# A change to a kernel

A Trainium2 kernel in raw Bass. Each change is traced through the code before it is run; then its result is given, and at the end why.

## The inputs

The reference program's inputs, by name, type and shape:

~~~text
L0_attn_x: float32 [8, 512, 128]
L0_attn_wq_w: float32 [128, 128]
L0_attn_wq_b: float32 [128]
L0_attn_wk_w: float32 [128, 128]
L0_attn_wk_b: float32 [128]
L0_attn_wv_w: float32 [128, 128]
L0_attn_wv_b: float32 [128]
L0_ffn_w1_w: float32 [512, 128]
L0_ffn_w1_s: float32 [512]
L0_ffn_w2_w: float32 [512, 128]
L0_ffn_w2_s: float32 [512]
L0_ffn_h1_w: float32 [512, 512]
L0_ffn_h1_s: float32 [512]
L0_ffn_h2_w: float32 [512, 512]
L0_ffn_h2_s: float32 [512]
L0_ffn_w3_w: float32 [128, 512]
L0_ffn_w3_s: float32 [128]
L1_attn_Wq: float32 [128, 128]
L1_attn_Wk: float32 [128, 128]
L1_attn_Wv: float32 [128, 128]
L1_attn_Wo: float32 [128, 128]
L1_ffn_w_gate: float32 [352, 128]
L1_ffn_w_up: float32 [352, 128]
L1_ffn_w_down: float32 [128, 352]
L2_attn_norm_w: float32 [128]
L2_attn_Wq: float32 [128, 128]
L2_attn_bq: float32 [128]
L2_attn_Wk: float32 [128, 128]
L2_attn_bk: float32 [128]
L2_attn_Wv: float32 [128, 128]
L2_attn_bv: float32 [128]
L2_attn_Wo: float32 [128, 128]
L2_attn_bo: float32 [128]
L2_ffn_wqkv: float32 [2, 128, 1536]
L2_ffn_q_scale: float32 [2, 64]
L2_ffn_k_scale: float32 [2, 64]
L2_ffn_wo: float32 [2, 512, 128]
L2_ffn_ln_g: float32 [2, 128]
L2_ffn_ln_b: float32 [2, 128]
L2_ffn_w1: float32 [2, 128, 682]
L2_ffn_b1: float32 [2, 682]
L2_ffn_w2: float32 [2, 341, 128]
L2_ffn_b2: float32 [2, 128]
L3_attn_Wk: float32 [32, 128]
L3_attn_Wv: float32 [32, 128]
L3_attn_Wq: float32 [32, 128]
L3_attn_Wo: float32 [128, 32]
L3_attn_ckw: float32 [32, 4]
L3_attn_ckb: float32 [32]
L3_attn_cvw: float32 [32, 4]
L3_attn_cvb: float32 [32]
L3_attn_cqw: float32 [32, 4]
L3_attn_cqb: float32 [32]
L3_attn_mW1: float32 [32, 32]
L3_attn_mW2: float32 [32, 32]
L3_attn_aW: float32 [32, 128]
L3_attn_ab: float32 [32]
L3_attn_eW: float32 [32, 128]
L3_attn_eb: float32 [32]
L3_attn_tW: float32 [32, 128]
L3_attn_tb: float32 [32]
L3_attn_norm_g: float32 [128]
L3_attn_gW: float32 [128, 128]
L3_attn_gb: float32 [128]
L3_ffn_w12: float32 [8, 512, 128]
L3_ffn_w3: float32 [8, 128, 256]
L3_ffn_gate_w: float32 [8, 128]
~~~

## The kernel

This version passes the check below. Parts that the changes do not touch are left out, as marked.

~~~python
from contextlib import ExitStack
import numpy as np
import concourse.bass as bass
from concourse import mybir
F32 = mybir.dt.float32
BF16 = mybir.dt.bfloat16
U32 = mybir.dt.uint32
U16 = mybir.dt.uint16
ALU = mybir.AluOpType
ACT = mybir.ActivationFunctionType
AX = mybir.AxisListType
P = 128
BATCH, T, D = 8, 512, 128
NT = T // P
H, HD = 16, 8
NG = H // 4
# ... lines 17 to 20 left out
INNER, LH, LD, WIN, HID2 = 512, 8, 64, 64, 341
# ... lines 22 to 28 left out
class Chain:
    def __init__(self, eng, sem):
        self.eng, self.sem, self.n = eng, sem, 0
# ... lines 32 to 37 left out
    def do(self, ins):
        self.tick(ins)
        self.wait()
class Kit:
    def __init__(self, nc, ctx):
        self.nc = nc
        self.pool = [ctx.enter_context(nc.semaphore(f"sig{i}")) for i in range(POOL)]
        self.saved = ctx.enter_context(nc.semaphore("parts_saved"))
        self.spread = [ctx.enter_context(nc.semaphore(f"quad_spread{g}")) for g in range(NG)]
        self.factor_stored = ctx.enter_context(nc.semaphore("factor_stored"))
        self.late_landed = ctx.enter_context(nc.semaphore("late_landed"))
        first = self.pool[0].num
        assert [s.num for s in self.pool + [self.saved] + self.spread + [self.factor_stored]] == list(
            range(first, first + POOL + NG + 2))
    def clear(self, spread=False, factor=True):
        first = self.pool[0].num
        self.nc.vector.sem_clear(range(first, first + (POOL + NG + 1 + factor if spread else POOL)))
        self.nc.all_engine_barrier()
NAMED = {}
def sbuf(nc, ctx, name, shape, dt=F32):
    NAMED[name] = NAMED.get(name, 0) + 1
    if NAMED[name] > 1:
        name = f"{name}_{NAMED[name]}"
    return ctx.enter_context(nc.sbuf_tensor(name, shape, dt))
def keep_busy(nc, K, bank, n):
    for _ in range(n):
        nc.tensor.matmul(K.ps[:, bank, :], K.identb[:, :], K.filler[:, :], start=True, stop=True)
def fp4_blocks(nc, ch, V, Q, a, acc, sc, rs, npart, n):
    nb = n // BLK
    blocks = lambda x: x.rearrange("p (b k) -> p b k", k=BLK)
    spread = lambda x: x.unsqueeze(2).to_broadcast([npart, nb, BLK])
    A = a[0:npart, 0:n]
    C = acc[0:npart, 0:n]
    s, r = sc[0:npart, 0:nb], rs[0:npart, 0:nb]
    ch.do(nc.vector.tensor_reduce(s, blocks(V), AX.X, ALU.max, apply_absolute_value=True))
# ... lines 73 to 92 left out
    for _ in fp4_blocks(nc, ch, values, q[:, :, :].rearrange("p c d -> p (c d)"), *scr, P, 9 * D):
# ... lines 94 to 106 left out
def fp4_scratch(nc, ctx, n, values=None):
# ... lines 108 to 110 left out
def prepare(nc, K, layer, beside=None, then=None, save=None):
    (vec, var_ready, rstd_ready, xn_ready, turned, xnT_ready, xr_ready, xr_turned, xrT_ready, projected,
     first, left, parts_ready, shifted) = K.pool[38:52]
# ... lines 114 to 118 left out
        then = then(shifted)
    bq = K.b2_q[:, 0:1] if rms else None
    bk = K.b2_k[:, 0:1] if rms else None
    with ExitStack() as tmp:
        rest = sbuf(nc, tmp, "rest", [P, 2, T])
        parts = K.parts
        srcT = K.xrT if rms else sbuf(nc, tmp, "prep_xnT", [P, T])
        with nc.Block() as block:
            @block.sync
            def _(sp):
                if save:
                    sp.dma_start(*save).then_inc(K.factor_stored, 16)
                for m in range(2):
                    sp.wait_ge(parts_ready, m + 1)
                    sp.dma_start(K.parts_d[m].rearrange("i p t -> p i t"),
                                 parts[:, m, :, :]).then_inc(K.saved, 16)
                if save:
                    sp.wait_ge(K.factor_stored, 16)
            @block.vector
            def _(dve):
# ... lines 139 to 157 left out
                normed = K.y if rms else K.xn
# ... lines 159 to 190 left out
            def _(pool):
                n = 2 * NT if rms else NT
                pool.wait_ge(var_ready, n // NT)
                nc.gpsimd.tensor_tensor(K.rstd[:, 0:n], K.var[:, 0:n], K.neghalf[:, 0:n],
                                        ALU.pow).then_inc(rstd_ready, 1)
                if then:
                    then[3](pool)
            @block.tensor
            def _(pe):
                keep_busy(nc, K, 3, 13)
                if rms:
                    for t in range(NT):
                        pe.wait_ge(xr_ready, t + 1)
                        nc.tensor.transpose(K.ps[:, 7, t * P:(t + 1) * P], K.xr[:, t, :],
                                            K.ident[:, :]).then_inc(xr_turned, 1)
                for t in range(NT):
                    pe.wait_ge(xn_ready, t + 1)
                    nc.tensor.transpose(K.ps[:, 6, t * P:(t + 1) * P], (K.y if rms else K.xn)[:, t, :],
                                        K.ident[:, :]).then_inc(turned, 1)
# ... lines 210 to 232 left out
            def _(act):
# ... lines 234 to 238 left out
                else:
                    act.wait_ge(turned, NT)
                    nc.scalar.activation(srcT[:, :], K.ps[:, 6, :], ACT.Identity).then_inc(xnT_ready, 1)
                for m, b in enumerate((bq, bk)):
                    act.wait_ge(projected, m + 1)
                    nc.scalar.activation(parts[:, m, 0, :], K.ps[:, 4 + m, :], ACT.Identity,
                                         bias=0.0 if b is None else b).then_inc(first, 1)
                if not rms:
                    beside.run(beside.on_scalar, -22)
                for m in range(2):
                    act.wait_ge(left, m + 1)
                    nc.scalar.activation(parts[:, m, 1, :], rest[:, m, :], ACT.Identity).then_inc(first, 1)
                if not rms:
                    beside.run(beside.on_scalar, -20)
                if then:
                    then[1](act)
def spread_loads(nc, K, engine, queries=True, keys=True, groups=range(NG)):
    engine.wait_ge(K.saved, 32)
# ... lines 257 to 264 stand in the diff
                engine.dma_start(K.qs[rows, heads, :],
                                 part(0)[i].unsqueeze(0).to_broadcast([3, HD, 4, T])).then_inc(K.spread[g], 16)
            if keys:
                engine.dma_start(K.ks[rows, heads, :], part(1)).then_inc(K.spread[g], 16)
class Beside:
    BEFORE = 0
# ... lines 271 to 275 left out
    MASKED_BY_TENSOR = 4 * NG
# ... lines 277 to 280 left out
    def run(self, work, step=1 << 20):
        while self.due.setdefault(id(work), -(1 << 10)) <= step:
            self.due[id(work)] = next(work, 1 << 30)
    def start(self, nc):
        self.due, self.started = {}, True
        self.on_tensor, self.on_scalar = self.tensor(nc.tensor), self.scalar(nc.scalar)
        self.on_vector, self.on_gpsimd = self.vector(nc.vector), self.gpsimd(nc.gpsimd)
        return self
def attention(nc, K, causal, wo=None, bo=None, combine=True, beside=None, after_store=False,
# ... lines 290 to 300 left out
    PER = len(items)
# ... lines 302 to 306 left out
    def at_step(s):
        g, i = divmod(s, 8)
        first = [PER * g + n for n in range(by_step[i], by_step[i + 1])] if 0 <= g < NG else []
# ... lines 310 to 317 left out
        _, maxima, second, _, _ = at_step(s)
# ... lines 319 to 322 left out
    with ExitStack() as tmp:
# ... lines 324 to 326 left out
        oT = sbuf(nc, tmp, "oT", [P, 2, T])
        rden = sbuf(nc, tmp, "rden", [P, NT, 4])
        with nc.Block() as block:
            @block.tensor
            def _(pe):
                def bank_read(*use):
                    if place[use] >= 3:
                        kind, n = uses[place[use] - 3]
                        pe.wait_ge(exped if kind == "second" else lo_ready, n + 1)
                def first_scores(n):
# ... lines 337 to 343 stand in the diff
                        mm = nc.tensor.matmul(K.ps[:, b, i * keys:(i + 1) * keys],
                                              K.qs[0:72, 4 * g + j, t * P:(t + 1) * P], K.ks[0:72, 4 * g + j, 0:keys],
                                              start=(i == 0), stop=not causal)
                    if causal:
                        n_heads = len(heads)
                        diagonal = K.ps[:, b, 0:n_heads * keys].rearrange("p (j k) -> p j k", k=keys)[:, :, keys - P:keys]
# ... lines 350 to 353 left out
                def second_scores(m):
# ... lines 355 to 360 left out
                    on_tensor = causal and m // 4 >= beside.MASKED_BY_TENSOR
# ... lines 362 to 368 left out
                for s in range(STEPS):
                    first, maxima, second, weigh, back = at_step(s)
                    for g in maxima:
# ... lines 372 to 376 left out
                        mm.then_inc(turned, 1)
# ... lines 378 to 386 left out
                    for n, m in zip((first + [None, None])[0:2], (second + [None, None])[0:2]):
                        if n is not None:
                            first_scores(n)
                            if causal and beside.FILLERS_FROM <= s < LAG:
                                keep_busy(nc, K, 3, 2 if waits_first and n == first[0] and s else 1)
# ... lines 392 to 482 left out
            def _(pool):
                if causal:
                    for q in range(4 * NG):
                        k = q % NT
                        beside.run(beside.on_gpsimd, LAG + 2 * q)
                        if q >= beside.MASKED_BY_TENSOR:
                            continue
                        pool.wait_ge(exped, 4 * (q + 1))
                        diagonal = probs[:, 4 * (q % QUADS):4 * (q % QUADS) + 4, k * P:(k + 1) * P]
                        nc.gpsimd.affine_select(diagonal, diagonal, [[0, 4], [1, P]], ALU.is_ge, 0.0, base=0,
                                                channel_multiplier=-1).then_inc(masked, 1)
                beside.run(beside.on_gpsimd)
            @block.vector
            def _(dve):
# ... lines 497 to 502 left out
                for s in range(-beside.BEFORE, STEPS):
                    first, maxima, _, _, back = at_step(s)
# ... lines 505 to 518 left out
                    for i, n in enumerate(first):
                        g, (t, heads) = n // PER, items[n % PER]
                        h, keys = 4 * g + heads[0], (t + 1) * P if causal else T
# ... lines 522 to 545 left out
        K.clear(spread=True)
class TernaryFfn(Beside):
# ... lines 548 to 550 left out
    def __init__(self, nc, K, ctx):
        self.nc, self.K = nc, K
        self.hid, self.gelu_done, self.out_done, self.g_in, self.g_ready, self.tanh_done = K.pool[24:30]
        self.h = K.region
        self.g = sbuf(nc, ctx, "hid_b", [P, 4, T])
        self.gate, self.half = K.g[:, :, :], self.g[:, 0, :].rearrange("p (t d) -> p t d", t=NT)
    def tensor(self, pe):
        nc, K = self.nc, self.K
        for layer, (w, src) in enumerate(((K.w0_h1, self.h), (K.w0_h2, self.g))):
# ... lines 560 to 579 left out
        nc, K = self.nc, self.K
        for layer, (s, dst) in enumerate(((K.s0_h1, self.g), (K.s0_h2, self.h))):
# ... lines 582 to 591 left out
        nc, K = self.nc, self.K
# ... lines 593 to 608 left out
    def __init__(self, nc, K, ctx, early):
        self.nc, self.K = nc, K
        (self.vec, self.xq_ready, self.turned, self.xqT_ready, self.projected, self.silu_done, self.h_done,
         self.hq_ready, self.hturned, self.hT_ready, self.down, self.g_ready) = K.pool[24:36]
        self.tanh_done = K.pool[36]
        self.xq = early[:, 0, :].rearrange("p (t d) -> p t d", t=NT)
        flat = K.region[:, :, :].rearrange("p c t -> p (c t)")
        self.xqT = flat[:, 3 * T:4 * T]
        self.h = flat[:, 0:NT * I1].rearrange("p (t i) -> p t i", t=NT)
        self.hT = sbuf(nc, ctx, "h1T", [P, 3, T])
        self.scr = fp4_scratch(nc, ctx, NT * I1, self.hT[:, :, :].rearrange("p c t -> p (c t)"))
        self.half, self.gate = [self.hT[:, i, :].rearrange("p (t d) -> p t d", t=NT) for i in range(2)]
    def tensor(self, pe):
        nc, K = self.nc, self.K
# ... lines 623 to 659 left out
        nc, K = self.nc, self.K
# ... lines 661 to 677 left out
        nc, K = self.nc, self.K
        ch = Chain(dve, self.vec)
        step = -self.BEFORE
        yield step
        for _ in fp4_blocks(nc, ch, K.xn[:, :, :].rearrange("p t d -> p (t d)"),
                            self.xq[:, :, :].rearrange("p t d -> p (t d)"), *self.scr, P, NT * D):
# ... lines 684 to 695 left out
        for _ in fp4_blocks(nc, ch, flat, flat, *self.scr, P, NT * I1):
# ... lines 697 to 704 left out
    def __init__(self, nc, K, early):
        self.nc, self.K = nc, K
        (self.vec, self.up, self.silu_done, self.hid_ready, self.out_done, self.used, self.gate_projected,
         self.gate_read, self.normed) = K.pool[52:60] + K.pool[61:62]
        self.a = early[:, 1:3, :]
        self.h = early[:, 3:7, :].rearrange("p (e c) t -> p e c t", c=2)
        self.late = range(E3 - len(self.DOWN), E3)
# ... lines 712 to 717 left out
        nc, K = self.nc, self.K
# ... lines 719 to 755 left out
        nc, K = self.nc, self.K
# ... lines 757 to 763 left out
        nc, K = self.nc, self.K
        ch = Chain(dve, self.vec)
# ... lines 766 to 798 left out
        nc, K = self.nc, self.K
# ... lines 800 to 803 left out
class AllLateExperts(LateExperts):
    UP, HID = range(2 * (E3 - NOW)), range(2 * (E3 - NOW))
    DOWN = ADD = range(E3 - NOW)
    def __init__(self, nc, K, early):
        super().__init__(nc, K, early)
        self.y_done, self.f_ready = K.pool[62:64]
    def scalar(self, act):
        yield from super().scalar(act)
        nc, K = self.nc, self.K
# ... lines 813 to 816 left out
        nc, K = self.nc, self.K
# ... lines 818 to 820 left out
class MiddleExpert(Beside):
# ... lines 822 to 824 left out
    def __init__(self, nc, K, slots):
        self.nc, self.K = nc, K
        self.h, self.gate, self.value = slots[0:2], slots[2], slots[3]
        (self.up, self.read, self.silu_done, self.hid_ready, self.out_done, self.scaled, self.used) = K.pool[17:24]
    def tensor(self, pe):
        nc, K = self.nc, self.K
# ... lines 831 to 849 left out
        nc, K = self.nc, self.K
# ... lines 851 to 866 left out
        nc, K = self.nc, self.K
# ... lines 868 to 883 left out
class TailExpert(Beside):
# ... lines 885 to 889 left out
    def __init__(self, nc, K, slots):
        self.nc, self.K = nc, K
        self.slots = slots
        (self.up, self.out_done, self.y_halved, self.vec, self.tanh_done, self.hid_ready, self.used,
         self.multiplied, self.added, self.f_ready) = K.pool[62:72]
    def tensor(self, pe):
        nc, K = self.nc, self.K
# ... lines 897 to 915 left out
        nc, K = self.nc, self.K
# ... lines 917 to 927 left out
        nc, K = self.nc, self.K
        ch = Chain(dve, self.vec)
# ... lines 930 to 948 left out
        nc, K = self.nc, self.K
# ... lines 950 to 960 left out
    while any(d is not None for d in due):
# ... lines 962 to 964 left out
class Fp4ThenExperts(Fp4Ffn):
# ... lines 966 to 968 left out
    def __init__(self, nc, K, ctx, early):
        super().__init__(nc, K, ctx, early)
        self.experts = LateExperts(nc, K, early)
        parts = K.parts[:, :, :, :].rearrange("p m i t -> p (m i t)").bitcast(F32)
        slots = [parts[:, i * T:(i + 1) * T] for i in range(3)] + [self.xqT]
        self.middle, self.tail = MiddleExpert(nc, K, slots), TailExpert(nc, K, slots)
        self.middle.h_done, self.middle.first_added = self.h_done, self.experts.used
        self.tail.middle_scaled, self.tail.middle_used = self.middle.scaled, self.middle.used
        self.tail.factor_normed, self.tail.ffn = self.experts.normed, self
        self.bank_used = self.tail.used, 1
# ... lines 979 to 987 left out
def last_experts(nc, K):
    with ExitStack() as tmp:
        work = AllLateExperts(nc, K, sbuf(nc, tmp, "early", [P, 7, T])).start(nc)
        with nc.Block() as block:
            @block.tensor
            def _(pe):
                work.run(work.on_tensor)
            @block.scalar
            def _(act):
                work.run(work.on_scalar)
            @block.vector
            def _(dve):
                work.run(work.on_vector)
            @block.gpsimd
            def _(pool):
                work.run(work.on_gpsimd)
            @block.sync
            def _(sp):
                sp.wait_ge(work.f_ready, 1)
# ... lines 1007 to 1013 stand in the diff
        act.wait_ge(turned, turns)
        nc.scalar.activation(K.shT[0:64, :], K.ps[0:64, bank, :], ACT.Identity).then_inc(shifted, 1)
    def vector(dve):
        nc.vector.memset(K.shT[64:128, 0:1], 0.0)
        dve.wait_ge(turned, turns)
        nc.vector.tensor_copy(K.shT[64:128, 1:T], K.ps[64:128, bank, 0:T - 1]).then_inc(shifted, 1)
    return scalar, vector
def local_qkv(nc, K, ctx, shifted):
    (projected, squared, v_copied, summed, clipped, rn_ready, rotated, q_scaled, k_scaled,
     qk_turned, copied, vec, added, k_added) = K.pool[0:14]
# ... lines 1024 to 1032 left out
    def tensor(pe, banks_free):
# ... lines 1034 to 1043 left out
        def turn(t):
            for m in range(2):
                pe.wait_ge((q_scaled, k_scaled)[m], t + 1)
                if t:
                    pe.wait_ge(copied, 2 * t - 1 + m)
# ... lines 1049 to 1065 left out
    def scalar(act):
        def copy(t):
            act.wait_ge(qk_turned, 2 * t + 1)
            nc.scalar.activation(K.qT[:, :, t * P:(t + 1) * P],
                                 K.ps[:, 6, :].rearrange("p (h t) -> p h t", t=P),
                                 ACT.Identity).then_inc(copied, 1)
# ... lines 1072 to 1089 left out
    def vector(dve):
        ch = Chain(dve, vec)
        for t in range(NT):
# ... lines 1093 to 1106 left out
            for m, (cos, sin) in enumerate(((K.cosq, K.sinq), (K.cosk, K.sink))):
                src = K.ps[:, b + m, :].rearrange("p (h two d) -> p h two d", two=2, d=LD // 2)
# ... lines 1109 to 1140 left out
def local_attention(nc, K, L):
# ... lines 1142 to 1145 left out
    with ExitStack() as tmp:
# ... lines 1147 to 1151 left out
        with nc.Block() as block:
            if L == 0:
                @block.sync
                def _(sp):
                    spread_loads(nc, K, sp)
            @block.tensor
            def _(pe):
# ... lines 1159 to 1175 left out
                def turn(w):
# ... lines 1177 to 1180 left out
                    first = blocks(u)[0]
# ... lines 1182 to 1230 left out
            def _(dve):
# ... lines 1232 to 1245 left out
                def copy(w):
                    p, u = divmod(w, 2)
                    first, n = blocks(u)
# ... lines 1249 to 1304 left out
            def _(pool):
                nc.gpsimd.memset(probs[:, :, :, :, 0:64], 0.0).then_inc(zeroed, 1)
                for w in range(UNITS):
                    pool.wait_ge(inverted, w + 1)
                    x = probs[:, w % RING, :, :, 64:256].rearrange("p e t k -> p (e t) k")
                    nc.gpsimd.tensor_tensor(
                        x, x, inv[:, w % 2, :, :].rearrange("p e t -> p (e t)").unsqueeze(2).to_broadcast([P, 4, SPAN]),
                        ALU.mult).then_inc(scaled, 1)
                if L:
                    next_power(nc, K, pool)
# ... lines 1315 to 1320 left out
        self.nc, self.K, self.L = nc, K, L
# ... lines 1322 to 1333 left out
        nc, K, L = self.nc, self.K, self.L
# ... lines 1335 to 1372 left out
        nc, K, L = self.nc, self.K, self.L
        self.shift_dve(dve)
        ch = Chain(dve, self.vec)
# ... lines 1376 to 1404 left out
        nc, K = self.nc, self.K
# ... lines 1406 to 1410 left out
        nc, K, L = self.nc, self.K, self.L
# ... lines 1412 to 1424 left out
class GluThenQkv(Glu):
    KEEPS_BUSY = False
    LAST_FILLERS = 3, 7
    MASKED_BY_TENSOR = 8
# ... lines 1429 to 1434 left out
    def __init__(self, nc, K, ctx):
        super().__init__(nc, K, ctx, 0, False)
        (self.turned2, self.shifted2, self.qk_done, self.v_done, self.squared, self.summed, self.rn_done, self.rotated,
         self.added, self.q_scaled, self.k_scaled, self.qk_turned, self.copied, self.v_copied, self.vec2,
         self.clipped) = K.pool[38:54]
        self.k_added, self.late_added, self.late_scaled = K.pool[54:57]
        self.sq = self.gl
        self.rot = [self.hn[:, :, :].rearrange("p t d -> p (t d)"), self.hnT[:, :]]
        self.qk = [[self.hid[:, 0, :], self.hid[:, 1, :]], [self.hid[:, 2, :], self.hid[:, 3, :]]]
        self.ssq = sbuf(nc, ctx, "ssq2", [P, 2, 2, LH])
        self.rn = sbuf(nc, ctx, "rn2", [P, 2, 2, LH])
        self.shift2 = copy_shifted(nc, K, self.turned2, self.shifted2, 7)
# ... lines 1447 to 1450 left out
        nc, K = self.nc, self.K
# ... lines 1452 to 1493 left out
        nc, K = self.nc, self.K
# ... lines 1495 to 1514 left out
    def vector(self, dve):
        yield from super().vector(dve)
        nc, K = self.nc, self.K
        ch = Chain(dve, self.vec2)
        heads = lambda x: x.rearrange("p (h d) -> p h d", d=LD)
        yield self.Y_STEP
        self.shift2[1](dve)
        for step, t, i in self.steps(2, 3, 4, 5, 6):
# ... lines 1523 to 1551 left out
            else:
                m = i - 3
                cos, sin = ((K.cosq, K.sinq), (K.cosk, K.sink))[m]
# ... lines 1555 to 1562 left out
                src = K.ps[:, b[m], :].rearrange("p (h two d) -> p h two d", two=2, d=LD // 2)
# ... lines 1564 to 1572 left out
    def gpsimd(self, pool):
        yield from super().gpsimd(pool)
        nc, K = self.nc, self.K
        for step, t, i in self.steps(2, 4, 5, 6):
# ... lines 1577 to 1590 left out
            elif i == 6:
                pool.wait_ge(self.rn_done, t + 1)
                pool.wait_ge(self.k_added, t + 1)
                x = self.qk[t % 2][1].rearrange("p (h d) -> p h d", d=LD)
                nc.gpsimd.tensor_tensor(x, x, self.rn[:, t % 2, 1, :].unsqueeze(2).to_broadcast([P, LH, LD]),
                                        ALU.mult).then_inc(self.k_scaled, 1)
            else:
# ... lines 1598 to 1604 stand in the diff
        ch.tick(nc.vector.bn_stats(K.stats[:, t, :], K.xn[:, t, :]))
    ch.wait()
    for t in range(NT):
        ch.tick(nc.vector.bn_aggr(K.mv[:, t, :], K.stats[:, t, :]))
    ch.wait()
# ... lines 1610 to 1617 stand in the diff
    nc.gpsimd.tensor_tensor(K.rstd[:, 0:NT], K.var[:, 0:NT], K.neghalf[:, 0:NT], ALU.pow).then_inc(rstd_ready, 1)
# ... lines 1619 to 1631 stand in the diff
    def tensor(self, pe):
        nc, K = self.nc, self.K
        yield self.TURN
        for t in range(NT):
            mm = nc.tensor.transpose(K.ps[:, 4, t * P:(t + 1) * P], K.xr[:, t, :], K.ident[:, :])
        mm.then_inc(self.turned, 1)
# ... lines 1638 to 1649 left out
        for c in range(4):
            yield self.GATES[c]
            b = 2 * (c % 2)
            if c == 0:
                pe.wait_ge(self.added, NT)
                if self.gate_landed:
                    pe.wait_ge(self.gate_landed, 32)
            if c >= 2:
                pe.wait_ge(self.h_ready, c - 1)
# ... lines 1659 to 1661 left out
    def scalar(self, act):
        nc, K = self.nc, self.K
        yield self.TURN
        act.wait_ge(self.turned, 1)
# ... lines 1666 to 1668 left out
        for m in range(2):
            act.wait_ge(self.qk_turned, m + 1)
            nc.scalar.activation(K.parts[:, m, 0, :], K.ps[:, 4 + m, :], ACT.Identity).then_inc(self.first, 1)
        for m in range(2):
            yield self.SECOND[m]
            act.wait_ge(self.left, m + 1)
            nc.scalar.activation(K.parts[:, m, 1, :], self.rest[:, m, :], ACT.Identity).then_inc(self.first, 1)
        for c in range(4):
            yield self.GATES[c]
            act.wait_ge(self.gate_up, c + 1)
            if c >= 2:
                act.wait_ge(self.h_ready, c - 1)
            nc.scalar.activation(self.a[:, c % 2, :], K.ps[:, 2 * (c % 2), :], ACT.Silu,
                                 scale=K.s0_1[:, c:c + 1]).then_inc(self.silu_done, 1)
    def vector(self, dve):
        nc, K = self.nc, self.K
        ch = Chain(dve, self.vec)
        heads = lambda a: a.rearrange("p (h d) -> p h d", d=HD)
        for t in range(NT):
# ... lines 1688 to 1690 left out
            nc.vector.tensor_tensor(K.v32[:, t, :, 0:HD], heads(K.ps[:, t, 2 * D:3 * D]),
                                    heads(K.b0_qkv[:, 2 * D:3 * D]), ALU.add).then_inc(self.added, 1)
        yield self.ROTATE
        ch.wait()
        for t in range(NT):
            x4 = self.qk[:, t, :].rearrange("p (m i two h) -> p m i two h", two=2, i=HD // 2, h=H)
            y4 = self.part[:, t, :].rearrange("p (m i two h) -> p m i two h", two=2, i=HD // 2, h=H)
            for e in range(2):
                sin = K.rope_sin[:, t, e, :].unsqueeze(1).unsqueeze(3).to_broadcast([P, 2, HD // 2, H])
                ch.tick(nc.vector.tensor_tensor(y4[:, :, :, e, :], x4[:, :, :, 1 - e, :], sin, ALU.mult))
        ch.wait()
        for t in range(NT):
            cos = K.rope_cos[:, t, :].unsqueeze(1).unsqueeze(3).to_broadcast([P, 2, HD, H])
# ... lines 1704 to 1714 left out
        for step, gate, i in works:
            yield step
            if gate:
                dve.wait_ge(self.silu_done, i + 1)
                nc.vector.scalar_tensor_tensor(K.region[:, i, :], K.ps[:, 2 * (i % 2) + 1, :], K.s0_2[:, i:i + 1],
                                               self.a[:, i % 2, :], ALU.mult, ALU.mult).then_inc(self.h_ready, 1)
            else:
                dve.wait_ge(self.first, 3 + i)
                nc.vector.tensor_tensor(K.parts[:, i, 2, :], self.rest[:, i, :], K.parts[:, i, 1, :],
                                        ALU.subtract).then_inc(self.parts_ready, 1)
    def store_parts(self, sp):
        for m in range(2):
            sp.wait_ge(self.parts_ready, m + 1)
            sp.dma_start(self.K.parts_d[m].rearrange("i p t -> p i t"),
                         self.K.parts[:, m, :, :]).then_inc(self.K.saved, 16)
class LastGlu(Glu):
# ... lines 1731 to 1733 left out
    def __init__(self, nc, K, ctx):
        super().__init__(nc, K, ctx, 1, True)
        self.back_bank, self.turn_bank, self.up_banks = 6, 7, [(6, 7), (2, 3)]
class GatedNorm(Beside):
    GATE, NORM = 20, 24
    def __init__(self, nc, K, glu):
        self.nc, self.K, self.glu = nc, K, glu
        self.silu_done, self.vec, self.var_ready, self.rstd_ready, self.xn_ready, self.turned, self.evac = K.pool[0:7]
    def tensor(self, pe):
        nc, K = self.nc, self.K
# ... lines 1744 to 1748 left out
        mm.then_inc(self.turned, 1)
    def scalar(self, act):
        nc, K = self.nc, self.K
# ... lines 1752 to 1755 left out
        act.wait_ge(self.turned, 1)
        nc.scalar.activation(K.xnT[:, :], K.ps[:, 7, :], ACT.Identity).then_inc(self.evac, 1)
    def vector(self, dve):
        nc, K = self.nc, self.K
        ch = Chain(dve, self.vec)
# ... lines 1761 to 1770 left out
        nc.vector.tensor_scalar(K.var[:, 0:NT], K.mv[:, :, 1], EPS_LN, None, ALU.add).then_inc(self.var_ready, 1)
        yield self.NORM
        dve.wait_ge(self.rstd_ready, 1)
        for t in range(NT):
            nc.vector.tensor_scalar(K.y[:, t, :], K.x[:, t, :], K.mv[:, t, 0:1], K.rstd[:, t:t + 1],
                                    ALU.subtract, ALU.mult).then_inc(self.xn_ready, 1)
    def gpsimd(self, pool):
        nc, K = self.nc, self.K
        yield self.GATE
# ... lines 1780 to 1814 stand in the diff
        glu = LastGlu(nc, K, tmp).start(nc)
        norm = GatedNorm(nc, K, glu).start(nc)
        nxt = NextQkv(nc, K, tmp, gate_landed).start(nc)
        STEPS = 30
        with nc.Block() as block:
            @block.tensor
            def _(pe):
                for s in range(STEPS):
                    if s == glu.UP_STEP + 2:
                        pe.wait_ge(nxt.added, NT)
                    glu.run(glu.on_tensor, s)
                    norm.run(norm.on_tensor, s)
                    nxt.run(nxt.on_tensor, s)
                keep_busy(nc, K, 6, 8)
            @block.scalar
            def _(act):
                for s in range(STEPS):
                    glu.run(glu.on_scalar, s)
                    norm.run(norm.on_scalar, s)
                    nxt.run(nxt.on_scalar, s)
            @block.vector
            def _(dve):
                for s in range(STEPS):
                    glu.run(glu.on_vector, s)
                    norm.run(norm.on_vector, s)
                    nxt.run(nxt.on_vector, s)
            @block.gpsimd
            def _(pool):
                for s in range(STEPS):
                    glu.run(glu.on_gpsimd, s)
                    norm.run(norm.on_gpsimd, s)
            @block.sync
            def _(sp):
                for i, (dst, src) in enumerate(K.w0_loads):
                    sp.dma_start(dst, src).then_inc(gate_landed if i < 2 else reloaded, 16)
                nxt.store_parts(sp)
                spread_loads(nc, K, sp, groups=(0,))
                sp.wait_ge(gate_landed, 32)
                sp.wait_ge(reloaded, 16 * (len(K.w0_loads) - 2))
# ... lines 1854 to 2030 left out
            def _(sp):
                sp.dma_start(K.x_d[b, :, :].rearrange("(t p) d -> p t d", p=P), K.x[:, :, :]).then_inc(stored, 16)
                spread_loads(nc, K, sp, groups=range(1, NG))
                sp.wait_ge(stored, 48)
        K.clear()
def rope_tables():
    theta = (np.float32(10000.0) ** (-2.0 * np.arange(HD // 2, dtype=np.float32) / HD)).astype(np.float32)
    ang = np.outer(np.arange(T, dtype=np.float32), theta).astype(np.float32).astype(np.float64)
    cos = np.repeat(np.cos(ang), 2, axis=1).astype(np.float32)
    sin = np.stack([-np.sin(ang), np.sin(ang)], axis=1).astype(np.float32)
    return (np.ascontiguousarray(cos.reshape(NT, P, HD).transpose(1, 0, 2)),
            np.ascontiguousarray(sin.reshape(NT, P, 2, HD // 2).transpose(1, 0, 2, 3)))
def xpos_tables():
# ... lines 2044 to 2053 left out
    tabs = np.stack([8 * np.cos(fr) * sc, 8 * np.sin(fr) * sc * sign, np.cos(fr) / sc, np.sin(fr) / sc * sign])
    return np.ascontiguousarray(tabs.reshape(4, NT, P, LD).transpose(2, 0, 1, 3).astype(np.float32))
def masks():
# ... lines 2057 to 2061 left out
    return np.concatenate([np.eye(P, dtype=np.float32), mq, mq.T, band0, band, band], axis=1)
def build_kernel(nc, A, out):
    NAMED.clear()
    with ExitStack() as ctx:
        K = Kit(nc, ctx)
        K.ps = ctx.enter_context(nc.psum_tensor("banks", [P, 8, 512], F32))
# ... lines 2068 to 2074 stand in the diff
            return sbuf(nc, c, name, shape, dt)
        K.ident = sb("ident", [P, P])
        K.neghalf = sb("neghalf", [P, 2 * NT * LH])
        K.stats = sb("stats", [P, NT, 6])
        K.mv = sb("mv", [P, NT, 2])
        K.var = sb("var", [P, 2 * NT])
        K.rstd = sb("rstd", [P, 2 * NT])
        with ExitStack() as loop:
            batch_loop(nc, K, loop, A, out)
        with ExitStack() as mem:
            memory(nc, K, mem, A, out)
def batch_loop(nc, K, ctx, A, out):
    def sb(name, shape, dt=F32):
# ... lines 2088 to 2094 stand in the diff
        t = sb(name + "_s", shape)
        ap = src.partition_broadcast(P) if bc else src
# ... lines 2097 to 2114 stand in the diff
    K.w_down = sb("w_down", [P, 3, D])
    K.w2_q, K.w2_k, K.w2_v, K.w2_ao = [whole(n) for n in ("w2_q", "w2_k", "w2_v", "w2_ao")]
    K.b2_q, K.b2_k = whole("b2_q"), whole("b2_k")
    K.rmsw_col = whole("rmsw_col", A["rmsw"].unsqueeze(1))
    K.b2_v, K.b2_ao, K.rmsw = [whole(n, bc=True) for n in ("b2_v", "b2_ao", "rmsw")]
    K.w2_qkv, K.w2_o, K.w2_up, K.w2_down, K.b2_up, K.b2_down, K.ln2_g, K.ln2_b = [], [], [], [], [], [], [], []
    for L in range(2):
# ... lines 2122 to 2130 left out
        late.append((w[:, 0:2, :], A[f"w2_down{L}"][0:2 * P, :].rearrange("(c p) d -> p c d", p=P)))
        late.append((w[0:n, 2, :], A[f"w2_down{L}"][2 * P:HID2, :]))
        K.w2_down.append(w)
    K.w3_up, K.w3_down, K.w3_gate, K.w3_kvq, K.w3_aet, K.w3_g = [
        whole(n) for n in ("w3_up", "w3_down", "w3_gate", "w3_kvq", "w3_aet", "w3_g")]
# ... lines 2136 to 2143 stand in the diff
    K.x, K.xn, K.att, K.g = [sb(n, [P, NT, D]) for n in ("x", "xn", "att", "g")]
    K.v32 = sb("v32", [P, NT, H, 32])
    K.xnT, K.pb, K.y_experts = sb("xnT", [P, T]), sb("pb", [P, NT, E3]), sb("y_experts", [P, NT, D])
    K.late_v = late_v + [K.xnT[:, :]]
    K.identb = sb("identb", [P, P], BF16)
    K.filler = sb("filler", [P, T], BF16)
    K.mask_q = sb("mask_q", [P, P], BF16)
# ... lines 2151 to 2200 stand in the diff
            @block.vector
            def _(dve):
# ... lines 2203 to 2232 stand in the diff
        with ExitStack() as prep:
            K.parts = sbuf(nc, prep, "parts", [P, 2, 3, T], BF16)
            probs = sbuf(nc, prep, "early", [P, 12, T])
            ffn = Fp4ThenExperts(nc, K, prep, probs).start(nc)
            prepare(nc, K, 1, beside=ffn)
            attention(nc, K, True, K.w1_o, beside=ffn, waits_first=10, probs=probs)
# ... lines 2239 to 2257 left out
def memory(nc, K, ctx, A, out):
    def sb(name, shape, dt=F32):
        return sbuf(nc, ctx, name, shape, dt)
    G, J, R = 2, 4, 4
# ... lines 2262 to 2270 left out
        sb(n, [P, G, T]) for n in ("om_s", "et_s", "E_all", "impulse", "A_all", "B_all")]
# ... lines 2272 to 2275 left out
    W, S, Wd, Sd, WS = [sb(n, [P, 2, G, 32]) for n in ("W", "S", "W_decayed", "S_decayed", "S_share")]
# ... lines 2277 to 2280 left out
    sg_f, sg_t, sg_r, h_t, dp_f, z_sq, hr, hra, hrb, ds, dst = [
        sb(n, [P, P]) for n in ("sg_f", "sg_t", "sg_r", "h_tok", "dp", "dz_sq", "hr", "hr_a", "hr_b",
                                "ds", "ds_part")]
# ... lines 2284 to 2295 left out
    sq, part = v_in, k_in[:, :, :].rearrange("p n (j d) -> p n j d", d=D)
    ss, rstd = sb("out_ss", [P, 2, J]), sb("out_rstd", [P, 2, J])
# ... lines 2298 to 2300 left out
    block = np.ascontiguousarray(np.kron(np.eye(J, dtype=np.float32), np.ones((32, CH), np.float32)).reshape(P, 1, J, CH))
    consts = [(blocks[:, :, :, :], nc.inline_tensor(block, name="blocks_c").ap())]
# ... lines 2303 to 2312 left out
    at = lambda t, c: t[:, :, c * CH:(c + 1) * CH]
# ... lines 2314 to 2323 left out
        def _(sp):
            sp.wait_ge(K.factor_stored, 16)
    K.clear()
    with nc.Block() as block:
# ... lines 2328 to 2345 left out
        def _(act):
            for m, dst_ in enumerate((k_in, v_in, q_f)):
                src = K.kvq_d[:, 32 * m:32 * m + 32, :].rearrange("(g j) p t -> j p g t", j=J)
# ... lines 2349 to 2867 left out
    for L in range(2):
# ... lines 2869 to 2901 left out
    A = {n[3:]: nc.dram_tensor(n, a.shape, mybir.dt.from_np(a.dtype), kind="ExternalInput").ap()
         for n, a in arrays.items()}
# ... lines 2904 to 2907 left out
~~~

## The check

Each version is built for the chip and then run in the instruction-level simulator with its race detector on. The run must end, and the outputs must be finite and agree with the reference within bounds. A version can fail by a data race, a semaphore race, a deadlock, NaN or inf, wrong values, a read of memory that it has not written, or a refusal by the build. The simulator fills memory that was never written with NaN and refuses most reads of bytes that still belong to an earlier tile.

## Change 1, to the kernel above

~~~diff
--- before.py
+++ after.py
@@ -257,8 +257,6 @@
     for g in groups:
         heads = slice(4 * g, 4 * g + 4)
         part = lambda m: K.parts_d[m].rearrange("i (d h) t -> i d h t", d=HD)[:, :, heads, :]
-        if keys:
-            engine.dma_start(K.ks[72:74, heads, :], K.ones_d[:, heads, :]).then_inc(K.spread[g], 16)
         for i in range(3):
             rows = slice(24 * i, 24 * i + 24)
             if queries:
@@ -337,7 +335,7 @@
                     g, (t, heads) = n // PER, items[n % PER]
                     b, keys = n % 2, (t + 1) * P if causal else T
                     if n % PER == 0:
-                        pe.wait_ge(K.spread[g], 7 * 16)
+                        pe.wait_ge(K.spread[g], 6 * 16)
                     if n >= 2:
                         pe.wait_ge(reduced, n - 1)
                     for i, j in enumerate(heads):
@@ -1007,7 +1005,7 @@
                 sp.dma_start(K.fac_d[BATCH, :, :].rearrange("(t p) d -> p t d", p=P),
                              K.g[:, :, :]).then_inc(K.factor_stored, 16)
                 for g in range(NG):
-                    sp.wait_ge(K.spread[g], 7 * 16)
+                    sp.wait_ge(K.spread[g], 6 * 16)
         K.clear(spread=True, factor=False)
 def copy_shifted(nc, K, turned, shifted, bank, turns=1):
     def scalar(act):
@@ -1598,7 +1596,7 @@
                 pool.wait_ge(self.rotated, 2 * t + 2)
                 nc.gpsimd.tensor_tensor(self.qk[t % 2][1], self.qk[t % 2][1], self.rot[1],
                                         ALU.add).then_inc(self.k_added, 1)
-def normalise_next(nc, K, dve):
+def normalise_next(nc, K, dve, normed=None):
     vec, var_ready, rstd_ready = K.pool[64:67]
     ch = Chain(dve, vec)
     for t in range(NT):
@@ -1610,8 +1608,10 @@
     nc.vector.tensor_scalar(K.var[:, 0:NT], K.mv[:, :, 1], EPS_LN, None, ALU.add).then_inc(var_ready, 1)
     dve.wait_ge(rstd_ready, 1)
     for t in range(NT):
-        nc.vector.tensor_scalar(K.xr[:, t, :], K.xn[:, t, :], K.mv[:, t, 0:1], K.rstd[:, t:t + 1],
-                                ALU.subtract, ALU.mult)
+        scaled = nc.vector.tensor_scalar(K.xr[:, t, :], K.xn[:, t, :], K.mv[:, t, 0:1], K.rstd[:, t:t + 1],
+                                         ALU.subtract, ALU.mult)
+        if normed:
+            scaled.then_inc(normed, 1)
 def next_power(nc, K, pool):
     _, var_ready, rstd_ready = K.pool[64:67]
     pool.wait_ge(var_ready, 1)
@@ -1619,13 +1619,14 @@
 class NextQkv(Beside):
     TURN, PROJECT, ADD, ROTATE, SUM, TURN_BACK, FIRST = 1, 3, (4, 5, 7, 8), 9, 11, 15, 15
     REST, SECOND, THIRD, GATES, GATED = 15, (17, 18), (19, 21), (20, 21, 26, 27), (22, 23, 27, 28)
-    def __init__(self, nc, K, ctx, gate_landed=None):
+    def __init__(self, nc, K, ctx, gate_landed=None, part=None):
         self.nc, self.K, self.gate_landed = nc, K, gate_landed
         (self.vec, self.turned, self.xnT_ready, self.projected, self.added, self.rotated, self.qk_turned, self.first,
          self.left, self.parts_ready, self.gate_up, self.silu_done, self.h_ready) = K.pool[38:51]
         self.xnT = sbuf(nc, ctx, "next_xnT", [P, T])
         self.qk = sbuf(nc, ctx, "qk", [P, NT, 2 * D])
-        self.part = sbuf(nc, ctx, "qk_sin", [P, NT, 2 * D])
+        self.part = sbuf(nc, ctx, "qk_sin", [P, NT, 2 * D]) if part is None else part
+        self.normed = K.pool[67]
         self.rest = sbuf(nc, ctx, "rest", [P, 2, T])
         self.a = sbuf(nc, ctx, "silu_a", [P, 2, T])
         self.warm = sbuf(nc, ctx, "warm", [P, 1])
@@ -1780,35 +1781,6 @@
         pool.wait_ge(self.var_ready, 1)
         nc.gpsimd.tensor_tensor(K.rstd[:, 0:NT], K.var[:, 0:NT], K.neghalf[:, 0:NT],
                                 ALU.pow).then_inc(self.rstd_ready, 1)
-def first_projections(nc, K):
-    with ExitStack() as tmp:
-        K.xr = sbuf(nc, tmp, "xr", [P, NT, D])
-        K.parts = sbuf(nc, tmp, "parts", [P, 2, 3, T], BF16)
-        nxt = NextQkv(nc, K, tmp).start(nc)
-        with nc.Block() as block:
-            @block.vector
-            def _(dve):
-                normalise_next(nc, K, dve)
-            @block.gpsimd
-            def _(pool):
-                next_power(nc, K, pool)
-        K.clear()
-        with nc.Block() as block:
-            @block.tensor
-            def _(pe):
-                nxt.run(nxt.on_tensor)
-            @block.scalar
-            def _(act):
-                nxt.run(nxt.on_scalar)
-                spread_loads(nc, K, act, queries=False)
-            @block.vector
-            def _(dve):
-                nxt.run(nxt.on_vector)
-            @block.sync
-            def _(sp):
-                nxt.store_parts(sp)
-                spread_loads(nc, K, sp, keys=False)
-        K.clear()
 def last_feed_forward(nc, K, ctx):
     gate_landed, reloaded = K.pool[60:62]
     with ExitStack() as tmp:
@@ -2068,7 +2040,6 @@
         K.x_d = nc.dram_tensor("x_scratch", [BATCH, T, D], F32, kind="Internal").ap()
         K.fac_d = nc.dram_tensor("factor_scratch", [BATCH + 1, T, D], F32, kind="Internal").ap()
         K.parts_d = nc.dram_tensor("parts_scratch", [2, 3, H * HD, T], BF16, kind="Internal").ap()
-        K.ones_d = nc.dram_tensor("ones_scratch", [2, H, T], BF16, kind="Internal").ap()
         K.kvq_d = nc.dram_tensor("kvq_scratch", [BATCH, 96, T], F32, kind="Internal").ap()
         K.aet_d = nc.dram_tensor("aet_scratch", [BATCH, 96, T], F32, kind="Internal").ap()
         def sb(name, shape, dt=F32, c=ctx):
@@ -2088,7 +2059,7 @@
         return sbuf(nc, ctx, name, shape, dt)
     def x_tiles(b):
         return A["x"][b, :, :].rearrange("(t p) d -> p t d", p=P)
-    first, soon, late = [], [], []
+    shown, projects, gates, tables, first, soon, late = [], [], [], [], [], [], []
     def whole(name, src=None, bc=False, loads=late):
         src = A[name] if src is None else src
         shape = ([P] + list(src.shape)) if bc else list(src.shape)
@@ -2097,18 +2068,20 @@
         full = tuple(slice(None) for _ in shape)
         loads.append((t[full], ap[full] if not bc else ap))
         return t
-    K.w0_qkv = whole("w0_qkv", loads=soon)
-    K.b0_qkv = whole("b0_qkv", bc=True, loads=soon)
+    K.w0_qkv = whole("w0_qkv", loads=projects)
+    K.b0_qkv = whole("b0_qkv", bc=True, loads=projects)
     shared = sb("shared", [P, 11 * T])
     K.w0_h1, K.w0_h2 = [shared[:, 4 * T * i:4 * T * (i + 1)].rearrange("p (k n) -> p k n", n=T) for i in range(2)]
     K.w0_1, K.w0_2 = shared[:, 8 * T:9 * T], shared[:, 9 * T:10 * T]
     K.w0_3 = shared[:, 10 * T:11 * T].rearrange("p (k n) -> p k n", n=D)
     K.w0_loads = [(K.w0_1, A["w0_1"][:, :]), (K.w0_2, A["w0_2"][:, :])] + [
         (t, A[n][:, :, :]) for t, n in ((K.w0_h1, "w0_h1"), (K.w0_h2, "w0_h2"), (K.w0_3, "w0_3"))]
-    soon.extend(K.w0_loads)
+    gates.extend(K.w0_loads[0:2])
+    soon.extend(K.w0_loads[2:])
     K.late_qT, K.late_kT = K.w0_h1, K.w0_h2
     late_v = [shared[:, (8 + t) * T:(9 + t) * T] for t in range(NT - 1)]
-    K.s0_1, K.s0_2, K.s0_h1, K.s0_h2 = [whole(n, loads=soon) for n in ("s0_1", "s0_2", "s0_h1", "s0_h2")]
+    K.s0_1, K.s0_2 = [whole(n, loads=projects) for n in ("s0_1", "s0_2")]
+    K.s0_h1, K.s0_h2 = [whole(n, loads=soon) for n in ("s0_h1", "s0_h2")]
     K.s0_3 = whole("s0_3", bc=True, loads=soon)
     K.w1_q, K.w1_k, K.w1_v, K.w1_o = [whole(n) for n in ("w1_q", "w1_k", "w1_v", "w1_o")]
     K.w_gu = sb("w_gu", [P, 2 * I1])
@@ -2136,8 +2109,8 @@
     K.g3_b, K.norm3 = whole("g3_b", bc=True), whole("norm3", bc=True)
     K.conv_w, K.conv_b, K.b3_aet = whole("conv_w"), whole("conv_b"), whole("b3_aet")
     cos, sin = rope_tables()
-    K.rope_cos = whole("rope_cos", nc.inline_tensor(cos, name="rope_cos_c").ap(), loads=soon)
-    K.rope_sin = whole("rope_sin", nc.inline_tensor(sin, name="rope_sin_c").ap(), loads=soon)
+    K.rope_cos = whole("rope_cos", nc.inline_tensor(cos, name="rope_cos_c").ap(), loads=projects)
+    K.rope_sin = whole("rope_sin", nc.inline_tensor(sin, name="rope_sin_c").ap(), loads=projects)
     K.iota8 = whole("iota8", nc.inline_tensor(np.arange(E3, dtype=np.float32), name="iota8_c").ap(), bc=True)
     K.cosq, K.sinq, K.cosk, K.sink = [[sb(f"{n}{L}", [P, NT, LD]) for L in range(2)]
                                       for n in ("cosq", "sinq", "cosk", "sink")]
@@ -2151,50 +2124,79 @@
     K.mask_k = sb("mask_k", [P, P], BF16)
     K.mask_bands = sb("mask_bands", [P, 3, P + WIN], BF16)
     K.region = sb("region", [P, 4, T])
-    soon.insert(0, (K.xn[:, :, :], x_tiles(0)))
+    K.qs, K.ks = sb("qs", [P, H, T], BF16), sb("ks", [P, H, T], BF16)
+    K.qT, K.kT, K.v_tm = K.late_qT, K.late_kT, K.late_v
+    K.oT = K.region
     with ExitStack() as tmp:
+        K.xr = sbuf(nc, tmp, "xr", [P, NT, D])
+        K.parts = sbuf(nc, tmp, "parts", [P, 2, 3, T], BF16)
         consts = masks()
         ct = sbuf(nc, tmp, "consts", [P, consts.shape[1]])
         tabs = sbuf(nc, tmp, "tabs", [P, 4, NT, LD])
         qks = sbuf(nc, tmp, "qks", [P, 2, 4, LD])
-        ones = sbuf(nc, tmp, "ones_rows", [2, H, T], BF16)
         w4, q4 = [sbuf(nc, tmp, n, [P, 9, D]) for n in ("w4", "wq4")]
         scr = fp4_scratch(nc, tmp, 9 * D)
+        sines = scr[0][:, 0:NT * 2 * D].rearrange("p (t d) -> p t d", t=NT)
         pads = [w4[96:P, 2, :], w4[96:P, 5, :], w4[:, 8, 96:P]]
+        shown.append((K.xn[:, :, :], x_tiles(0)))
+        projects.insert(0, (K.ident[:, :], nc.inline_tensor(np.eye(P, dtype=np.float32), name="ident_c").ap()))
+        tables.append((tabs[:, :, :, :], nc.inline_tensor(xpos_tables(), name="xpos_c").ap()))
+        tables.append((qks[:, :, :, :], A["qk_scales"].partition_broadcast(P)))
+        tables.append((ct[:, :], nc.inline_tensor(consts, name="masks_c").ap()))
         for c, n in ((0, "w_gate"), (3, "w_up")):
             first.append((w4[:, c:c + 2, :], A[n][0:2 * P, :].rearrange("(c p) d -> p c d", p=P)))
             first.append((w4[0:I1 - 2 * P, c + 2, :], A[n][2 * P:I1, :]))
         first.append((w4[:, :, :].rearrange("p c d -> p (c d)")[:, 6 * D:6 * D + I1], A["w_downr"]))
-        first.append((K.ident[:, :], nc.inline_tensor(np.eye(P, dtype=np.float32), name="ident_c").ap()))
-        first.append((ct[:, :], nc.inline_tensor(consts, name="masks_c").ap()))
-        first.append((tabs[:, :, :, :], nc.inline_tensor(xpos_tables(), name="xpos_c").ap()))
-        first.append((qks[:, :, :, :], A["qk_scales"].partition_broadcast(P)))
         K.late_loads = len(late)
         turns = weight_turns(K, q4)
-        first_landed, soon_landed, filled, vec, pvec, quantized, turned, copied = K.pool[0:8]
+        (shown_in, projects_in, gates_in, tables_in, first_in, soon_in, ones_set, v_set, half_set, vec, pvec, quantized,
+         turned, copied) = K.pool[0:14]
+        nxt = NextQkv(nc, K, tmp, gates_in, sines).start(nc)
+        def fetch(engine, loads, landed):
+            for dst, src in loads:
+                engine.dma_start(dst, src).then_inc(landed, 16)
         with nc.Block() as block:
             @block.sync
             def _(sp):
-                for loads, landed in ((first, first_landed), (soon, soon_landed), (late, K.late_landed)):
-                    for dst, src in loads[0::2]:
-                        sp.dma_start(dst, src).then_inc(landed, 16)
-                sp.wait_ge(filled, 1)
-                sp.dma_start(K.ones_d, ones[:, :, :]).then_inc(K.factor_stored, 16)
-                sp.wait_ge(K.factor_stored, 16)
-                sp.wait_ge(soon_landed, 16 * len(soon))
+                fetch(sp, shown, shown_in)
+                fetch(sp, projects[2::2], projects_in)
+                fetch(sp, gates[1:], gates_in)
+                fetch(sp, tables[1:], tables_in)
+                fetch(sp, first[0::2], first_in)
+                fetch(sp, soon[0::2], soon_in)
+                fetch(sp, late[0:16], K.late_landed)
+                nxt.store_parts(sp)
+                sp.wait_ge(ones_set, 1)
+                spread_loads(nc, K, sp, keys=False)
+                fetch(sp, late[28::2], K.late_landed)
+                sp.wait_ge(soon_in, 16 * len(soon))
             @block.scalar
             def _(act):
-                for loads, landed in ((first, first_landed), (soon, soon_landed), (late, K.late_landed)):
-                    for dst, src in loads[1::2]:
-                        act.dma_start(dst, src).then_inc(landed, 16)
+                fetch(act, projects[0:1], projects_in)
+                fetch(act, projects[1::2], projects_in)
+                fetch(act, gates[0:1], gates_in)
+                fetch(act, tables[0:1], tables_in)
+                nxt.run(nxt.on_scalar, nxt.TURN)
+                fetch(act, first[1::2], first_in)
+                fetch(act, soon[1::2], soon_in)
+                fetch(act, late[16:28], K.late_landed)
+                act.wait_ge(projects_in, 16 * len(projects))
+                nxt.run(nxt.on_scalar)
+                act.wait_ge(ones_set, 1)
+                spread_loads(nc, K, act, queries=False)
+                fetch(act, late[29::2], K.late_landed)
             @block.gpsimd
             def _(pool):
                 ch = Chain(pool, pvec)
-                nc.gpsimd.memset(ones[:, :, :], 1.0).then_inc(filled, 1)
+                nc.gpsimd.memset(K.neghalf[:, :], -0.5).then_inc(half_set, 1)
+                ch.do(nc.gpsimd.memset(K.v32[:, :, :, :], 0.0))
+                nc.gpsimd.memset(K.v32[:, :, :, HD:HD + 1], 1.0).then_inc(v_set, 1)
+                pool.wait_ge(half_set, 1)
+                next_power(nc, K, pool)
+                pool.wait_ge(K.pool[66], 1)
+                nc.gpsimd.memset(K.ks[64:96, :, :], 1.0).then_inc(ones_set, 1)
+                pool.wait_ge(ones_set, 1)
                 nc.gpsimd.memset(K.filler[:, :], 1.0)
-                ch.do(nc.gpsimd.memset(K.v32[:, :, :, :], 0.0))
-                nc.gpsimd.memset(K.v32[:, :, :, HD:HD + 1], 1.0)
-                nc.gpsimd.memset(K.neghalf[:, :], -0.5)
                 nc.gpsimd.memset(K.xnT[:, :], 0.0)
                 nc.gpsimd.memset(K.pb[:, :, :], 0.0)
                 nc.gpsimd.memset(K.y_experts[:, :, :], 0.0)
@@ -2203,30 +2205,36 @@
                 ch = Chain(dve, vec)
                 for pad in pads:
                     ch.do(nc.vector.memset(pad, 1.0))
-                dve.wait_ge(first_landed, 16 * len(first))
+                dve.wait_ge(shown_in, 16 * len(shown))
+                normalise_next(nc, K, dve, nxt.normed)
+                dve.wait_ge(tables_in, 16 * len(tables))
+                for L in range(2):
+                    for m, t in enumerate((K.cosq[L], K.sinq[L], K.cosk[L], K.sink[L])):
+                        nc.vector.tensor_tensor(t[:, :, :], tabs[:, m, :, :],
+                                                qks[:, L, m, :].unsqueeze(1).to_broadcast([P, NT, LD]), ALU.mult)
+                dve.wait_ge(projects_in, 16 * len(projects))
+                dve.wait_ge(v_set, 1)
+                nxt.run(nxt.on_vector)
+                dve.wait_ge(first_in, 16 * len(first))
                 quantize_weights(nc, K, w4, q4, scr, ch, quantized)
                 o = 0
                 for t in (K.identb[:, :], K.mask_q[:, :], K.mask_k[:, :], *[K.mask_bands[:, i, :] for i in range(3)]):
                     n = t.shape[1]
                     nc.vector.tensor_copy(t, ct[:, o:o + n])
                     o += n
-                for L in range(2):
-                    for m, t in enumerate((K.cosq[L], K.sinq[L], K.cosk[L], K.sink[L])):
-                        nc.vector.tensor_tensor(t[:, :, :], tabs[:, m, :, :],
-                                                qks[:, L, m, :].unsqueeze(1).to_broadcast([P, NT, LD]), ALU.mult)
                 dve.wait_ge(turned, len(turns))
                 for _, _, ps, dst in turns:
                     nc.vector.tensor_copy(dst, ps).then_inc(copied, 1)
             @block.tensor
             def _(pe):
+                pe.wait_ge(projects_in, 16 * len(projects))
+                pe.wait_ge(nxt.normed, NT)
+                nxt.run(nxt.on_tensor)
+                pe.wait_ge(nxt.h_ready, 4)
                 pe.wait_ge(quantized, 1)
                 for src, n, ps, _ in turns:
                     nc.tensor.transpose(ps, src, K.ident[0:n, 0:n]).then_inc(turned, 1)
         K.clear()
-    K.qs, K.ks = sb("qs", [P, H, T], BF16), sb("ks", [P, H, T], BF16)
-    K.qT, K.kT, K.v_tm = K.late_qT, K.late_kT, K.late_v
-    K.oT = K.region
-    first_projections(nc, K)
     with nc.Fori(0, BATCH, hint_back_edge=True) as b:
         with ExitStack() as tmp:
             attention(nc, K, False, beside=TernaryFfn(nc, K, tmp), after_store=True, fetched=True, x_in=K.xn)
~~~

### Trace

1. Hunks in order.
 - `spread_loads`: drops the `K.ones_d` DMA into `K.ks[72:74]`, so one fewer increment on `K.spread[g]`.
 - `first_scores`, `last_experts`: wait becomes `6 * 16`.
 - `normalise_next`: optional `normed` increment on the four writes of `K.xr`.
 - `NextQkv`: optional `part`; `self.normed = K.pool[67]`.
 - `first_projections` and `K.ones_d`: removed.
 - Loads are split into `shown`, `projects`, `gates`, `tables`, `first`, `soon`, `late`, with semaphores in `K.pool[0:14]` for all but `late`.
 - `K.qs`, `K.ks` are allocated before the setup scratch; `K.xr`, `K.parts` and `nxt` live inside it; `part` is `sines`, a view of `scr[0]`.
 - The setup block runs the first projections on all engines; GpSimd sets `K.ks[64:96]` to 1.0.

2. Spread counts. For each group the loop over `i` gives 3 query and 3 key DMAs, so 6 * 16 = 96. In setup SP issues `keys=False` (48) and Activation `queries=False` (48). In the loop, group 0 comes from `last_feed_forward` and groups 1 to NG-1 from the closing block, each with both halves: 96. `local_attention` with L == 0 also issues both. Both printed waits ask for 96, which is also the full total, so no partial DMA count can satisfy them. `K.clear()` after setup clears only POOL semaphores, so `saved` and `spread` survive into the first attention, which clears them with `spread=True`.

3. Who writes the ones now? `nc.gpsimd.memset(K.ks[64:96, :, :], 1.0).then_inc(ones_set, 1)` covers rows 72 and 73. The key DMA with `i = 2` writes rows 48 to 71, overlapping 64 to 71. Is that ordered? Activation runs `act.wait_ge(ones_set, 1)` before its `spread_loads`, so the DMA follows the memset. Later key DMAs end at row 71 and leave rows 72 and 73 alone. `K.ks` is now allocated outside `tmp`, so setup scratch cannot take its bytes. No printed line writes rows 72:74 again; any use of `K.ks` as scratch would be in omitted lines.

4. `factor_stored`. The old setup left it at 16; now it enters the loop at 0. The printed users are `prepare`, which increments before its own wait, and `last_experts`, which increments for the wait in `memory`. The first attention clears the range anyway. What `after_store` waits for is left out; no printed line needs the old value.

5. Load coverage. `projects` holds ident, w0_qkv, b0_qkv, s0_1, s0_2, rope_cos, rope_sin: 7. Activation takes 0 and 1, 3, 5; SP takes 2, 4, 6. `gates` has 2: Activation 0, SP 1, total 32, matching `pe.wait_ge(self.gate_landed, 32)`. `tables` has 3, split 1 and 2; `first` has 5, split 3 and 2; `shown` has 1. `late` is 0:16, 16:28, then 28 onward by parity, which covers every entry once. All waits use the full total. Every pool-range load is waited on before `K.clear()`: shown, tables, first on Vector, projects on three engines, gates on TensorE, soon on SP. `late_landed` is outside the pool.

6. Could the engines block each other? Activation calls `nxt.run(nxt.on_scalar, nxt.TURN)`; due goes from -1024 to 1, and since 1 <= 1 the generator continues into `act.wait_ge(self.turned, 1)`. That needs the TensorE transposes, which need `projects_in` 112 and `nxt.normed` 4. Activation has already issued its projects, gates and tables; SP issues its share without waiting. `normed` needs `shown_in` 16 and `rstd_ready`. GpSimd reaches `next_power` after its own memsets and waits for `var_ready`, which Vector posts after the statistics. Nothing in this chain needs the `first` or `soon` loads that Activation issues afterwards. The chain closes.

7. Vector next waits for `tables_in` 48, `projects_in` 112 and `v_set` 1, then runs all of `nxt.on_vector`. TensorE and Activation run their generators alongside; Activation waits for `projects_in` before `scale=K.s0_1`. SP waits in `store_parts` for `parts_ready`, then spreads. SP's `ones_set` wait depends on GpSimd, which is free after `rstd_ready`. No return edge to Vector exists from SP beyond loads already issued.

8. Operands newly overlapped. The old barrier ordered `K.xr` before TensorE; now `pe.wait_ge(nxt.normed, NT)` does, counting all four t. `K.v32` gets zeros, then after `ch.do` ones in column HD, then `v_set`; Vector's `K.v32[:, t, :, 0:HD]` writes follow. `K.neghalf` is guarded by `half_set`. `K.pool[66]` is `rstd_ready` from `K.pool[64:67]`, so that GpSimd wait is met by its own pow.

9. Semaphore indices: setup 0 to 13, `nxt` 38 to 50, normalisation 64 to 66, `normed` 67. They are disjoint. In `last_feed_forward` `normed` is only named. The two Chains on Vector in setup besides `vec` use 64 and 38, so their counts do not mix.

10. Does `sines` clash with quantization? It takes NT * 2 * D = 1024 columns of scratch made for 9 * D = 1152, and `fp4_blocks` slices its first scratch as `a[0:npart, 0:n]`. The printed writer of `self.part` is Vector, and `quantize_weights` is issued on Vector after the whole generator; that generator must pass waits such as `self.silu_done` and `self.first`, downstream of the turned rotation result. This is a reuse after reading, ordered by those waits. It closes.

11. PSUM between `nxt` and the weight turns: TensorE waits `nxt.h_ready` 4 before writing. Vector's fourth gated product follows all its bank reads, and it waits `silu_done` 4 from Activation, whose reads of banks 4 and 5 precede that in FIFO. So bank readers have finished whichever banks `turns` use. `quantized` then guards `q4`, and ident came with `projects_in`.

12. Legality and lifetime. The memset starts at partition 64 on 32 partitions in SBUF, which GpSimd may write. `K.parts` is read by the store DMAs, and `K.saved` 32 is waited on before the block ends. In-flight spreads touch only DRAM and persistent `K.qs`, `K.ks`. Space: qs and ks add 32 KiB during setup while the 16 KiB ones tile goes; the loop phases carry both plus `early` of 24 KiB and more. The full total cannot be formed.

13. No fault was found. The riskiest new access is the key DMA over rows 64 to 71 of `K.ks` beside the GpSimd memset, closed by `act.wait_ge(ones_set, 1)`. Remaining doubt is setup space and omitted users of `K.ks`. The forecast is a pass.

Verdict before the run: it passes the check (chance of passing: 80 in 100).

### Result

The version passed the check. It also gave the right result on a Trainium2 chip.

## Why change 1 passed

A near version failed with a data race:

~~~text
RaceCondition: Serialization hazard (Pool instruction with Q7 core 4 writing SBUF partitions 64-79 then Pool instruction with Q7 core 0 writing SBUF partitions 64-79): the earlier instruction is Pool instruction #9 and engine Pool is only synchronized with Pool instructions through #6 when the current instruction issues; two Q7 cores both reading, or both writing, the same 16 SBUF partitions at the same time can corrupt data and hang the Pool engine (seen on trn2 hardware). Make the Pool engine wait for the earlier instruction's completion before it issues the current one.
Earlier instruction:
[cut]
~~~

From that version to this one:

~~~diff
--- before.py
+++ after.py
@@ -2194,5 +2194,7 @@
                 pool.wait_ge(half_set, 1)
                 next_power(nc, K, pool)
+                pool.wait_ge(K.pool[66], 1)
                 nc.gpsimd.memset(K.ks[64:96, :, :], 1.0).then_inc(ones_set, 1)
+                pool.wait_ge(ones_set, 1)
                 nc.gpsimd.memset(K.filler[:, :], 1.0)
                 nc.gpsimd.memset(K.xnT[:, :], 0.0)
~~~

The weakest place is `nc.gpsimd.memset(K.ks[64:96, :, :], 1.0)`. Pool cores are counted from the operand's start partition, so core 0 writes partitions 64-79 here. In the full-height instructions around it, those partitions belong to core 4. The Trainium skill's GPSIMD page says consecutive Pool instructions are not a barrier between cores. The message adds the deciding rule: two cores writing the same 16 partitions at once can corrupt data and hang the engine, so Pool must wait for the earlier instruction.

The near version lacked both waits. Its message, core 4 writing 64-79 and then core 0 writing 64-79, fits a full-height instruction followed by the `K.ks` memset. The name is cut; the earlier one is likely the `ALU.pow` in `next_power`, which stands directly before and writes `K.rstd`.

`pool.wait_ge(K.pool[66], 1)` closes this: index 66 is `rstd_ready`, which that pow increments on completion. The earlier `K.v32` memsets are full height, so each core finishes its share of them before its share of the pow.

`pool.wait_ge(ones_set, 1)` closes the reverse case, core 0 against core 4 of the `K.filler` memset. No run with only one of the two waits is shown.

The trace in hindsight. The pass was forecast without testing its main risk. Step 8 saw that the first added wait "is met by its own pow" but not what it orders. Step 12 stopped at "which GpSimd may write" and never set the memset beside its Pool neighbours. Step 13 is false: "The riskiest new access is the key DMA over rows 64 to 71"; the near run shows it is the memset's core 0 on partitions 64-79. The load counts of step 5 and 6 * 16 = 96 recount correctly.

Step 10 leans on left-out lines: the body of `fp4_scratch` and part of the rotation code. So does step 11, for the order of Vector's bank reads. The pass settles for this build and run the doubts on setup space and omitted users of `K.ks`.

To carry over. When a change adds a Pool instruction whose operand starts above partition 0 between full-height ones, map each operand's partitions to cores from its own start, and look for a Pool wait on completion both before and after it.
